# A change to a kernel

A Trainium2 kernel in raw Bass. Each change is traced through the code before it is run; then its result is given, and at the end why.

## The inputs

From the reference program:

~~~python
kernel_name = 'mk_audio_tower_d1_tok_aud1d512_r4_067c72'
~~~

The reference program's inputs, by name, type and shape:

~~~text
x: float32 [32, 40000]
L0_ffn_Wq: float32 [512, 128]
L0_ffn_bq: float32 [512]
L0_ffn_ln_g: float32 [64]
L0_ffn_ln_b: float32 [64]
L0_ffn_keys0: float32 [64, 32]
L0_ffn_keys1: float32 [64, 32]
L0_ffn_expert_down: float32 [4096, 128]
L0_ffn_expert_up: float32 [4096, 128]
~~~

## The kernel

This version passes the check below. Parts that the changes do not touch are left out, as marked.

~~~python
from contextlib import ExitStack
import numpy as np
import concourse.bass as bass
from concourse import mybir
F32 = mybir.dt.float32
BF16 = mybir.dt.bfloat16
U32 = mybir.dt.uint32
ALU = mybir.AluOpType
ACT = mybir.ActivationFunctionType
AX = mybir.AxisListType
D = 128
B, LEN = 32, 40000
NF = LEN // D + 1
TAIL = LEN - (NF - 1) * D
PAIRS = B // 2
PT = 2 * NF
NT = 5
START = [0, 128, 256, 384, PT - 128]
NTILES = PAIRS * NT
CH = [(0, 128), (128, 128), (256, NF - 256)]
H, QD, HALF, KEYS, TOP = 8, 64, 32, 64, 16
CAND = [(0, 1, 16, 0), (1, 1, 8, 16), (2, 2, 5, 24), (4, 4, 3, 34), (8, 8, 1, 46)]
NC = 54
NC8 = 38
FOLD = [(slice(34, 38), 0, 12), (slice(38, 42), 0, 8), (slice(42, 46), 0, 4), (slice(50, 54), 0, 4),
        (slice(46, 50), 1, 4), (slice(32, 34), 1, 12)]
NX, NY = 32, 4
NS = 4
NG, NQ = 4, 32
PICKED = -1000.0
SHIFT = 64.0
BASE = 768.0
RING = [0, 1, 0, 1, 2]
F_USES = [
    ["xT0", "hc0", "xnT0", "S00", "S02", "S11", "O0", "hT0", "P00", "P02", "VT0", "P10", "P12", "VT1", "ST1"],
    ["xT1", "hc1", "xnT1", "S01", "S10", "S12", "O1", "hT1", "P01", "P03", "P11", "P13", "VAR", "ST0"],
]
READ = {"VAR": ("stat_full", 1, 1), "ST0": ("stdT_full", 2, 1), "ST1": ("stdT_full", 2, 2)}
for _b in range(2):
    READ[f"xT{_b}"] = ("xT_copied", 2, _b + 1)
    READ[f"hc{_b}"] = ("hcs_full", 2, _b + 1)
    READ[f"xnT{_b}"] = ("xnT_copied", 2, _b + 1)
    READ[f"O{_b}"] = ("h2c_full", 2, _b + 1)
    READ[f"VT{_b}"] = ("vt_full", 2, _b + 1)
    READ[f"hT{_b}"] = ("hidTn_full", 2, _b + 1)
    for _c in range(3):
        READ[f"S{_b}{_c}"] = ("e_full", 6, 3 * _b + _c + 1)
    for _c in range(4):
        READ[f"P{_b}{_c}"] = ("sq_full", 8, 4 * _b + _c + 1)
def ring_use(k, t):
    return 2 * k + t // 2 if t < NT - 1 else k
def after(eng, sem, value):
    if isinstance(value, int) and value <= 0:
        return
    eng.wait_ge(sem, value)
def exists(k, t, lag):
    return not isinstance(k, int) or 0 <= NT * k + t - lag < NTILES
def build(nc, x, Wq, bq, ln_g, ln_b, keys0, keys1, down, up, ident_d, dct_d, indc_d, sel_d, row8_d, sel3_d, out):
    h2_dram = nc.dram_tensor("h2_scratch", [B * NF, D], F32).ap()
    out_rows = out.rearrange("b f d -> (b f) d")
    ctx = ExitStack()
    with ctx:
        def sb(name, shape, dt=F32):
            return ctx.enter_context(nc.sbuf_tensor(name, shape, dt))
        def pb(name, shape):
            return ctx.enter_context(nc.psum_tensor(name, shape, F32))
        def sem(name):
            return ctx.enter_context(nc.semaphore(name))
        ident = sb("ident", [128, 128])
# ... lines 70 to 81 left out
        WK = sb("WK", [128, 1024])
        bKs = sb("bKs", [81, 1024], BF16)
        WB = indc[:, 4, 24:40]
        Bc2 = sb("Bc2", [128, 16])
        C2 = sb("C2", [128, 2])
        gcol = sb("gcol", [128, 1])
        gsq = sb("gsq", [128, 1])
        bqc = sb("bqc", [128, 4])
        wmean = sb("wmean", [128, H])
        bmean = sb("bmean", [128, H])
        kin = sb("kin", [64, 2, HALF])
        ksq = sb("ksq", [64, 2, HALF])
        kss = sb("kss", [64, 2])
        kxh = sb("kxh", [64, 2])
        ky = sb("ky", [64, 2])
        ka = sb("ka", [64, 2])
        KB = sb("KB", [128, 256])
        DT = sb("DT", [128, 128])
        upR = sb("upR", [128, NY, D])
        xin = sb("xin", [128, 2, 3, D])
        xT = sb("xT", [128, PT])
        hcs = sb("hcs", [128, 2, 3, D + 1])
        xns = sb("xns", [128, 2, 3, D + 1])
        xnT = xT
        E = sb("E", [128, 2, 3, NF])
        h2c = sb("h2c", [128, 2, 3, D])
        h2n = sb("h2n", [128, 2, 3, D])
        hid = sb("hid", [128, 2, 3, D])
        hidTn = sb("hidTn", [128, PT])
        hidT = sb("hidT", [128, NT, 128])
        sq = sb("sq", [128, 4, PT])
        statT = sb("statT", [40, PT])
        rden = sb("rden", [128, 6])
        ss = [sb(f"ss{i}", [128, 6]) for i in (1, 2)]
        sv = [sb(f"sv{i}", [128, 6]) for i in (1, 2)]
        sxh = [sb(f"sxh{i}", [128, 6]) for i in (1, 2)]
        sy = [sb(f"sy{i}", [128, 6]) for i in (1, 2)]
        sa = sb("sa", [128, 40])
        v3 = sb("v3", [128, 40])
        xh3 = sb("xh3", [128, 40])
        y3 = sb("y3", [128, 40])
        std = sb("std", [128, 40])
        sdr = sb("sdr", [128, 40])
        one = sb("one", [128, 40])
        stdin = sb("stdin", [128, NT, 3, 3, 9], BF16)
        stdT = sb("stdT", [81, NT, 128], BF16)
        nA = sb("nA", [128, 80])
        nB = sb("nB", [128, 80])
        nC = sb("nC", [128, 80])
        nw = sb("nw", [128, 80])
        n2 = sb("n2", [128, 80])
        xh4 = sb("xh4", [128, 80])
        na = sb("na", [128, 80])
# ... lines 135 to 159 left out
        alpha = sb("alpha", [128, 3, 2, 128, NQ], BF16)
        WD = sb("WD", [128, 3, 3 * NY, NQ])
        ws = sb("ws", [128, NY, NQ])
        GL = sb("GL", [128, NY, NT, NQ])
        G = sb("G", [128, NY, NQ])
# ... lines 165 to 174 left out
        row8 = spare[0:9, 2560:3072]
        bm1 = spare[0:9, 3072:3584]
        down_in = spare[:, 3584:3712]
        spare1 = alpha[:, 1, :, :, :].rearrange("p a m q -> p (a m q)").bitcast(F32)
        WgN = spare1[:, 0:512].rearrange("p (c d) -> p c d", c=4)
        BmT = spare1[:, 512:548].rearrange("p (c h) -> p c h", c=4)
        tmpb = spare1[:, 1024:1536]
        bkr = spare1[0:9, 1536:2560]
        sel3 = spare1[0:9, 2560:2803]
        WgT = spare1[:, 2880:3392]
        Bm = spare1[0:9, 3392:3904]
        gB = spare1[:, 3904:3968]
        bB = spare1[:, 3968:4032]
        spare2 = alpha[:, 2, :, :, :].rearrange("p a m q -> p (a m q)")
        bk = spare2[0:9, 0:3072].rearrange("p (j n) -> p j n", j=3)
        sel3b = spare2[0:9, 3072:3315].rearrange("p (j n) -> p j n", j=3)
        bsq = spare1[:, 2816:2880]
        SC = pb("SC", [128, 1024])
        U = pb("U", [128, 512])
        EB = pb("EB", [128, 512])
        STE = EB[:, 0:256]
        QB = [pb(f"QB{i}", [128, 512]) for i in range(2)]
        FO = QB[1][:, 384:512]
        FB = [pb(f"FB{i}", [128, 512]) for i in range(2)]
        names = """loaded head_loaded xin_zeroed zeroed wqT_full bmean_full wmean_full wcT_full bqc_in_full gbq_full bm_half bqT_full kss_part
            knewton kn_full kbT_full dT_full weights_ready x_full xT_copied ss1_full
            guess1 guess2 guess3 guess4 kguess newton1 xn_full xnT_copied e_full rden_full h2c_full ss2_full newton2 h2_full
            hid_full hidTn_full sq_full v3_full newton3 std_full stdT_full hidT_full
            inner_full gelu_full gl_full hcs_full scores_full sraw_full eb_full
            rn_steps halves_full vs_full cs_full idxf_full ci_full c2_full zexp_full m_full wexp_full zs_full
            rz_full wz_full y_full st_full w1_full rest1_full w2_full rest2_full w3_full his_full lo_full
            beta_full alpha_full bw_full quads_full wd_full ws_steps g_full gd_full fo_full fin_full
            top_chain cand_chain identb_full wgn_psum wgn_full wk_psum wk_full bk_steps bks_psum bks_full
            wb_steps stat_full vt_full std_steps nrm_steps n2_steps """.split()
        s = {n: sem(n) for n in names}
        h2_stored = [sem(f"h2_stored{b}") for b in range(2)]
        out_stored = [sem(f"out_stored{i}") for i in range(3)]
        res_full = [sem(f"res_full{i}") for i in range(3)]
        f_full = [sem("f0_full"), sem("f1_full")]
        def f_use(name):
            bank = 0 if name in F_USES[0] else 1
            return bank, F_USES[bank].index(name)
        def f_claim(eng, name, j):
            b, i = f_use(name)
            what, per, at = READ[F_USES[b][i - 1]]
            after(eng, s[what], per * (j if i else j - 1) + at)
            return FB[b]
        def f_wait(eng, name, j):
            b, i = f_use(name)
            eng.wait_ge(f_full[b], len(F_USES[b]) * j + i + 1)
            return FB[b]
        def drive(eng, slot, front, late):
            for t in range(-1, NT):
# ... lines 228 to 235 left out
            def pair(k, fronts):
                for t in range(NT):
                    for p in range(4):
                        slot(k, t, p)
                        if fronts > 0:
                            front(k + 1, t, p)
                        if fronts > 1 and t == NT - 1 and p >= 2:
                            front(k + 2, -1, p)
# ... lines 244 to 250 left out
        def _(sp):
# ... lines 252 to 279 left out
            def front(j, t, p):
                if (t, p) == (2, 0):
                    if not isinstance(j, int) or j + 1 < PAIRS:
                        load_x(j + 1)
                if (t, p) in ((2, 1), (2, 2)):
                    b = p - 1
                    row = (2 * j + b) * NF
                    sp.wait_ge(s["h2_full"], 2 * j + b + 1)
                    sp.dma_start(h2_dram[bass.ds(row, 256), :].rearrange("(c p) d -> p c d", c=2),
                                 h2n[:, b, 0:2, :]).then_inc(h2_stored[b], 16)
                    sp.dma_start(h2_dram[bass.ds(row + 256, NF - 256), :],
                                 h2n[0:NF - 256, b, 2, :]).then_inc(h2_stored[b], 16)
# ... lines 292 to 312 left out
            drive(sp, slot, front, lambda t, p: None)
            for i, uses in enumerate((2 * PAIRS, 2 * PAIRS, PAIRS)):
                sp.wait_ge(out_stored[i], 16 * uses + 16)
        @block.tensor
        def _(pe):
            mm = nc.tensor.matmul
            def transposes(name, j, src, rows_done):
                b = int(name[-1])
                bank = f_claim(pe, name, j)
                rows_done()
                for c, (st, n) in enumerate(CH):
                    last = nc.tensor.transpose(bank[:, st:st + n], src[0:n, b, c, 0:D], ident[0:n, 0:n])
                last.then_inc(f_full[f_use(name)[0]], 1)
            def front(j, t, p):
# ... lines 327 to 331 left out
                if (t, p) == (-1, 3):
                    for b in range(2):
                        bank = f_claim(pe, f"hc{b}", j)
                        pe.wait_ge(s["xT_copied"], 2 * j + b + 1)
                        for c, (st, n) in enumerate(CH):
                            last = mm(bank[0:n, 129 * c:129 * c + 129], xT[:, NF * b + st:NF * b + st + n], dct[:],
                                      start=True, stop=True)
                        last.then_inc(f_full[b], 1)
                if (t, p) == (0, 3):
                    for b in range(2):
                        transposes(f"xnT{b}", j, xns, lambda: pe.wait_ge(s["xn_full"], 2 * j + b + 1))
                if (t, p) in ((0, 3), (1, 0)):
                    b = t
                    for c, (st, n) in enumerate(CH):
                        name = f"S{b}{c}"
                        bank = f_claim(pe, name, j)
                        pe.wait_ge(s["xnT_copied"], 2 * j + b + 1)
                        mm(bank[0:n, 0:NF], xnT[:, NF * b + st:NF * b + st + n], xnT[:, NF * b:NF * b + NF],
                           start=True, stop=True).then_inc(f_full[f_use(name)[0]], 1)
                if (t, p) == (1, 1):
                    for b in range(2):
                        bank = f_claim(pe, f"O{b}", j)
                        pe.wait_ge(s["e_full"], 6 * j + 3 * b + 3)
                        for c, (si, ni) in enumerate(CH):
                            for cj, (sj, nj) in enumerate(CH):
                                last = mm(bank[0:ni, 129 * c:129 * c + 129], E[0:nj, b, cj, si:si + ni],
                                          xns[0:nj, b, cj, :], start=(cj == 0), stop=(cj == 2))
# ... lines 359 to 394 left out
            def inner(k):
                pe.wait_ge(s["sraw_full"], NT * k + NT)
                for y in range(NY):
                    at = 160 * y if y < 3 else 512
                    for g in range(NG):
                        w = DT[:, y:128:NY]
                        last = mm(SC[32 * g:32 * g + 32, at:at + 160], w, hidT[:, :, NQ * g:NQ * g + NQ], start=True, stop=True)
                last.then_inc(s["inner_full"], 1)
            def scores(k1, t1):
                pe.wait_ge(s["hidT_full"], k1 + 1)
                pe.wait_ge(s["stdT_full"], 2 * k1 + 2)
                after(pe, s["sraw_full"], NT * k1 + t1)
                after(pe, s["gelu_full"], k1)
                for half in range(2):
                    cols = slice(512 * half, 512 * half + 512)
                    mm(SC[:, cols], hidT[:, t1, :], WK[:, cols], start=True, stop=False)
                    last = mm(SC[:, cols], stdT[:, t1, :], bKs[:, cols], start=False, stop=True)
                last.then_inc(s["scores_full"], 1)
            def rows(src, eye, dst, end):
                for a in range(2):
                    last = mm(dst[:, 128 * a:128 * a + 128], src[:, 16 * a:16 * a + 16, :].rearrange("p c h -> p (c h)"),
                              eye[:], start=(a == 0), stop=False, skip_group_check=True)
                for i, (cells, a, row) in enumerate(FOLD):
                    w = H * (cells.stop - cells.start)
                    last = mm(dst[8 * row:8 * row + w, 128 * a:128 * a + 128],
                              src[:, cells, :].rearrange("p c h -> p (c h)"), eye[:], start=False,
                              stop=(end and i == len(FOLD) - 1), skip_group_check=True)
                return last
            def less(buf, i):
                return mm(U[:, 0:256], minusb[:], wp[:, buf, i, :], start=False, stop=(i == 1), skip_group_check=True)
# ... lines 425 to 463 left out
            def late(t, p):
# ... lines 465 to 470 left out
                if (t, p) == (1, 2):
# ... lines 472 to 478 left out
                    last.then_inc(s["kbT_full"], 1)
                    pe.wait_ge(s["weights_ready"], 5)
                if (t, p) == (1, 3):
                    for c in range(4):
# ... lines 483 to 507 left out
        def _(act):
            A = nc.scalar.activation
            def setup():
                act.wait_ge(s["kbT_full"], 1)
                A(KB[:], SC[:, 0:256], ACT.Copy).then_inc(s["weights_ready"], 1)
                act.wait_ge(s["dT_full"], 1)
                A(DT[:], QB[0][:, 0:128], ACT.Copy).then_inc(s["weights_ready"], 1)
                act.wait_ge(s["bqT_full"], 1)
                A(bqc[:], QB[1][:, 0:4], ACT.Copy).then_inc(s["weights_ready"], 1)
                A(identb[:], ident[:], ACT.Copy).then_inc(s["identb_full"], 1)
                A(minusb[:], ident[:], ACT.Copy, scale=-1.0).then_inc(s["identb_full"], 1)
                act.wait_ge(s["weights_ready"], 5)
                act.wait_ge(s["zeroed"], 2)
                A(sel3b[:].rearrange("p j n -> p (j n)"), sel3[:], ACT.Copy).then_inc(s["identb_full"], 1)
            def guess(p, x_, scale, bias, sem_, value):
                A(p, x_, ACT.Ln, scale=scale, bias=bias).then_inc(sem_, 1)
                act.wait_ge(sem_, value)
                A(p, p, ACT.Exp, scale=-0.5).then_inc(sem_, 1)
            def row_guess(i, j):
                sem_ = s["guess1"] if i == 0 else s["guess2"]
                act.wait_ge(s["ss1_full"] if i == 0 else s["ss2_full"], 2 * j + 2)
                guess(sxh[i][:], ss[i][:], (2.0 * D) ** (2.0 / 3.0) / D, cmin[:, 1:2], sem_, 3 * j + 1)
                A(sv[i][:], ss[i][:], ACT.Identity, bias=cmin[:, 0:1]).then_inc(sem_, 1)
            def squares(dst, src, over, b, done):
                for c, (st, n) in enumerate(CH):
                    last = A(over[0:n, b, c, 0:D], src(c, n), ACT.Square, accum_out=dst[0:n, 3 * b + c:3 * b + c + 1])
                last.then_inc(done, 1)
                return last
            def front(j, t, p):
                if (t, p) == (-1, 3):
                    if j == 0:
                        act.wait_ge(s["zeroed"], 2)
                    for b in range(2):
                        bank = f_wait(act, f"xT{b}", j)
                        A(xT[:, NF * b:NF * b + NF], bank[:, 0:NF], ACT.Copy).then_inc(s["xT_copied"], 1)
                if (t, p) == (0, 0):
                    for b in range(2):
                        bank = f_wait(act, f"hc{b}", j)
                        squares(ss[0], lambda c, n: bank[0:n, 129 * c:129 * c + D], xns, b, s["ss1_full"])
                    row_guess(0, j)
                    for b in range(2):
                        bank = f_wait(act, f"hc{b}", j)
                        after(act, s["h2c_full"], 2 * j + b - 1)
                        A(hcs[:, b, 0:2, :], bank[:, 0:258].rearrange("p (c d) -> p c d", c=2), ACT.Copy)
                        n = CH[2][1]
                        A(hcs[0:n, b, 2, :], bank[0:n, 258:387], ACT.Copy).then_inc(s["hcs_full"], 1)
                if (t, p) == (0, 2):
                    act.wait_ge(s["newton1"], 4 * j + 4)
                    act.wait_ge(s["hcs_full"], 2 * j + 2)
                    for b in range(2):
                        for c, (st, n) in enumerate(CH):
                            last = A(xns[0:n, b, c, 0:D], hcs[0:n, b, c, 0:D], ACT.Copy,
                                     scale=sy[0][0:n, 3 * b + c:3 * b + c + 1])
                        last.then_inc(s["xn_full"], 1)
                if (t, p) == (0, 3):
                    for b in range(2):
                        bank = f_wait(act, f"xnT{b}", j)
                        A(xnT[:, NF * b:NF * b + NF], bank[:, 0:NF], ACT.Copy).then_inc(s["xnT_copied"], 1)
                if (t, p) in ((0, 3), (1, 0)):
                    b = t
                    after(act, s["gl_full"], j - 1)
                    for c, (st, n) in enumerate(CH):
                        name = f"S{b}{c}"
                        bank = f_wait(act, name, j)
                        A(E[0:n, b, c, :], bank[0:n, 0:NF], ACT.Exp, bias=cneg64[0:n, :]).then_inc(s["e_full"], 1)
                if (t, p) == (2, 0):
                    for b in range(2):
                        act.wait_ge(s["h2c_full"], 2 * j + b + 1)
                        squares(ss[1], lambda c, n: h2c[0:n, b, c, :], hid, b, s["ss2_full"])
                    row_guess(1, j)
                    for b in range(2):
                        after(act, h2_stored[b], 32 * j)
                        for c, (st, n) in enumerate(CH):
                            last = A(h2n[0:n, b, c, :], h2c[0:n, b, c, :], ACT.Identity, bias=hcs[0:n, b, c, D:D + 1])
                        last.then_inc(s["h2_full"], 1)
                if (t, p) == (2, 1):
                    act.wait_ge(s["newton2"], 4 * j + 4)
                    for b in range(2):
                        for c, (st, n) in enumerate(CH):
                            last = A(hid[0:n, b, c, :], h2c[0:n, b, c, :], ACT.Copy,
                                     scale=sy[1][0:n, 3 * b + c:3 * b + c + 1])
                        last.then_inc(s["hid_full"], 1)
                if (t, p) == (2, 2):
                    for b in range(2):
                        bank = f_wait(act, f"hT{b}", j)
                        A(hidTn[:, NF * b:NF * b + NF], bank[:, 0:NF], ACT.Copy).then_inc(s["hidTn_full"], 1)
                if (t, p) in ((2, 2), (3, 0)):
                    b = t - 2
                    for c in range(4):
                        bank = f_wait(act, f"P{b}{c}", j)
                        A(sq[:, c, NF * b:NF * b + NF], bank[:, 0:NF], ACT.Square, bias=bqc[:, c:c + 1]
                          ).then_inc(s["sq_full"], 1)
                if (t, p) in ((2, 3), (3, 1)):
                    b = t - 2
                    bank = f_wait(act, f"VT{b}", j)
                    after(act, s["stat_full"], j)
                    A(statT[:, NF * b:NF * b + NF], bank[0:40, 0:NF], ACT.Copy).then_inc(s["vt_full"], 1)
                if (t, p) == (3, 3):
                    act.wait_ge(s["v3_full"], j + 1)
                    guess(xh3[:], v3[:], 2.0 ** (2.0 / 3.0), 0.0, s["guess3"], 2 * j + 1)
                if (t, p) == (4, 0):
                    act.wait_ge(s["hidTn_full"], 2 * j + 2)
                    A(hidT[:, 0:4, :].rearrange("p t c -> p (t c)"), hidTn[:, 0:512], ACT.Copy)
                    A(hidT[:, 4, :], hidTn[:, START[4]:PT], ACT.Copy).then_inc(s["hidT_full"], 1)
                if (t, p) == (4, 0):
                    bank = f_wait(act, "ST0", j)
                    A(stdT[:, 0:4, :], bank[0:81, :].rearrange("p (t c) -> p t c", t=4), ACT.Copy).then_inc(s["stdT_full"], 1)
                    bank = f_wait(act, "ST1", j)
                    A(stdT[:, 4, :], bank[0:81, 0:128], ACT.Copy).then_inc(s["stdT_full"], 1)
            def slot(k, t, p):
                n = NT * k + t
                if p == 0 and exists(k, t, 2):
# ... lines 620 to 623 left out
                    after(act, s["y_full"], n - 2)
                    A(m[:], c2[:], ACT.Relu, scale=-1.0, bias=cpick[:]).then_inc(s["m_full"], 1)
                    after(act, s["wz_full"], n - 2)
                    A(wexp[:], cs[:, buf, :, :], ACT.Exp).then_inc(s["wexp_full"], 1)
                if p == 0 and exists(k, t, 3):
                    buf = RING[(t - 3) % NT]
                    act.wait_ge(s["st_full"], n - 2)
                    after(act, s["bw_full"], n - 4)
                    A(wp[:, buf, 0, :], U[:, 0:256], ACT.Copy).then_inc(s["w1_full"], 1)
                if p == 1 and exists(k, t, 5):
                    act.wait_ge(s["g_full"], n - 4)
                    for g in range(NG):
                        r = slice(32 * g, 32 * g + 32)
                        last = A(Gd[r, :, 32 * g:32 * g + 32], G[r, :, :], ACT.Copy)
                    last.then_inc(s["gd_full"], 1)
                if p == 0 and exists(k, t, 1):
# ... lines 640 to 653 left out
                if p == 3 and t == 0 and exists(k, 0, 0):
                    act.wait_ge(s["n2_steps"], 2 * k + 2)
                    guess(xh4[:], n2[:], 2.0 ** (2.0 / 3.0), 0.0, s["guess4"], 2 * k + 1)
                if p == 3 and t == NT - 1 and exists(k, 0, 0):
                    act.wait_ge(s["gelu_full"], k + 1)
                    after(act, s["g_full"], NT * k)
                    A(GL[:].rearrange("p y t q -> p (y t q)"), GLn, ACT.Copy).then_inc(s["gl_full"], 1)
                if p == 1 and exists(k, t, -1):
                    buf = RING[(t + 1) % NT]
                    act.wait_ge(s["scores_full"], n + 2)
                    after(act, s["halves_full"], n)
                    A(sraw[:, buf, :], SC[:], ACT.Copy).then_inc(s["sraw_full"], 1)
                if p == 1 and exists(k, t, 3):
                    act.wait_ge(s["rest1_full"], n - 2)
                    A(wp[:, RING[(t - 3) % NT], 1, :], U[:, 0:256], ACT.Copy).then_inc(s["w2_full"], 1)
                if p == 2 and exists(k, t, 3):
                    act.wait_ge(s["rest2_full"], n - 2)
                    A(wp[:, RING[(t - 3) % NT], 2, :], U[:, 0:256], ACT.Copy).then_inc(s["w3_full"], 1)
                if exists(k, t, 4):
                    act.wait_ge(s["quads_full"], 4 * (n - 4) + p + 1)
                if p == 3 and exists(k, t, 5):
                    buf = RING[t]
                    act.wait_ge(s["fo_full"], n - 4)
                    act.wait_ge(out_stored[buf], 16 * ring_use(k - 1, t) + 16)
                    A(ofin[:, buf, :], FO, ACT.Copy).then_inc(s["fin_full"], 1)
                if exists(k, t, 4):
                    if p == 0:
                        after(act, s["ws_steps"], 2 * (n - 5))
                    blocks = QB[p % 2][:, 0:384].rearrange("p (u s g) -> p s u g", u=8, g=NG)
                    for g in range(NG):
                        r = slice(32 * g, 32 * g + 32)
                        last = A(WD[r, RING[(t - 4) % NT], :, 8 * p:8 * p + 8], blocks[r, :, :, g], ACT.Copy)
                    last.then_inc(s["wd_full"], 1)
            def late(t, p):
                if (t, p) == (0, 3):
                    act.wait_ge(s["kss_part"], 3)
                    guess(kxh[:], kss[:], 2.0 ** (2.0 / 3.0), 0.0, s["kguess"], 1)
                if (t, p) == (1, 3):
                    setup()
                if (t, p) == (2, 0):
                    act.wait_ge(s["wgn_psum"], 1)
                    A(WgN[:].rearrange("p c d -> p (c d)"), U[:], ACT.Copy)
                    A(BmT[:].rearrange("p c h -> p (c h)"), EB[:, 0:36], ACT.Copy).then_inc(s["wgn_full"], 1)
                if (t, p) == (2, 1):
                    act.wait_ge(s["wk_psum"], 1)
                    A(WK[:], SC[:], ACT.Copy).then_inc(s["wk_full"], 1)
                if (t, p) == (3, 1):
                    act.wait_ge(s["bks_psum"], 1)
                    A(bKs[:], SC[0:81, :], ACT.Copy).then_inc(s["bks_full"], 1)
            drive(act, slot, front, late)
        @block.gpsimd
        def _(pool):
            tt = nc.gpsimd.tensor_tensor
            def step(out_, x_, p, a, lead, sem_, base):
                tt(a, p, p, ALU.mult).then_inc(sem_, 1)
                pool.wait_ge(sem_, base + 1)
                tt(a, a, x_, ALU.mult).then_inc(sem_, 1)
                pool.wait_ge(sem_, base + 2)
                tt(a, lead, a, ALU.subtract).then_inc(sem_, 1)
                pool.wait_ge(sem_, base + 3)
                tt(out_, p, a, ALU.mult).then_inc(sem_, 1)
            def setup():
                nc.gpsimd.memset(xin[:], 0.0).then_inc(s["xin_zeroed"], 1)
                nc.gpsimd.memset(ss[0][:], 1.0)
                nc.gpsimd.memset(ss[1][:], 1.0)
                nc.gpsimd.memset(clead[:], 1.5 * 2.0 ** (1.0 / 3.0))
                nc.gpsimd.memset(crow[:], 1.5 * (2.0 * D) ** (1.0 / 3.0))
                nc.gpsimd.memset(cmin[:, 0:1], D * 1e-5)
                nc.gpsimd.memset(cmin[:, 1:2], 1e-5 * (2.0 * D) ** (2.0 / 3.0))
                nc.gpsimd.memset(one[:], 1.0)
                nc.gpsimd.memset(kp[:], 0.0).then_inc(s["zeroed"], 1)
                nc.gpsimd.memset(xns[:], 1.0)
                nc.gpsimd.memset(stdin[:], 0.0)
                nc.gpsimd.memset(Gd[:], 0.0)
                nc.gpsimd.memset(cneg64[:], -SHIFT)
                nc.gpsimd.memset(cpick[:], PICKED + 1.0)
                for c in range(NS):
                    nc.gpsimd.memset(cdig[:, c:c + 1], BASE - float(NY * NX // NS * c))
                nc.gpsimd.memset(cquart[:], -0.75).then_inc(s["zeroed"], 1)
                pool.wait_ge(s["zeroed"], 2)
                nc.gpsimd.memset(stdin[:, :, 0, :, 8:9], 1.0)
            def late(t, p):
                if (t, p) == (0, 3):
                    pool.wait_ge(s["kss_part"], 3)
                    pool.wait_ge(s["kguess"], 2)
                    step(ky[:], kss[:], kxh[:], ka[:], clead[0:64, 0:2], s["knewton"], 0)
            def front(j, t, p):
                if (t, p) == (0, 2):
                    pool.wait_ge(s["guess1"], 3 * j + 3)
                    step(sy[0][:], sv[0][:], sxh[0][:], sa[:, 0:6], crow[:], s["newton1"], 4 * j)
                if (t, p) == (2, 0):
                    pool.wait_ge(s["guess2"], 3 * j + 3)
                    step(sy[1][:], sv[1][:], sxh[1][:], sa[:, 0:6], crow[:], s["newton2"], 4 * j)
                if (t, p) == (3, 3):
                    pool.wait_ge(s["v3_full"], j + 1)
                    pool.wait_ge(s["guess3"], 2 * j + 2)
                    step(y3[:], v3[:], xh3[:], sa[:], clead[:, 0:40], s["newton3"], 4 * j)
                    pool.wait_ge(s["newton3"], 4 * j + 4)
                    tt(std[:], v3[:], y3[:], ALU.mult).then_inc(s["std_steps"], 1)
                    def parts(i):
                        return stdin[:, :, i, :, 0:H]
                    def thrice(a):
                        return a.rearrange("p (t h) -> p t h", t=NT).unsqueeze(2).to_broadcast([128, NT, 3, H])
                    by_tile = "p (t h) -> p t h"
                    pool.wait_ge(s["std_steps"], 5 * j + 1)
                    tt(parts(0), thrice(std[:]), thrice(one[:]), ALU.mult).then_inc(s["std_steps"], 1)
                    pool.wait_ge(s["std_steps"], 5 * j + 2)
                    tt(sdr[:].rearrange(by_tile, t=NT), std[:].rearrange(by_tile, t=NT), parts(0)[:, :, 0, :],
                       ALU.subtract).then_inc(s["std_steps"], 1)
                    pool.wait_ge(s["std_steps"], 5 * j + 3)
                    tt(parts(1), thrice(sdr[:]), thrice(one[:]), ALU.mult).then_inc(s["std_steps"], 1)
                    pool.wait_ge(s["std_steps"], 5 * j + 4)
                    tt(sdr[:].rearrange(by_tile, t=NT), sdr[:].rearrange(by_tile, t=NT), parts(1)[:, :, 0, :],
                       ALU.subtract).then_inc(s["std_steps"], 1)
                    pool.wait_ge(s["std_steps"], 5 * j + 5)
                    tt(parts(2), thrice(sdr[:]), thrice(one[:]), ALU.mult).then_inc(s["std_full"], 1)
            def half_norms(j):
                def halves(a):
                    return a.rearrange("p (n a) -> p n a", a=2)
                def both(a):
                    return a.unsqueeze(2).to_broadcast([128, 40, 2])
# ... lines 775 to 778 left out
                pool.wait_ge(s["nrm_steps"], 4 * j + 2)
                tt(nw[:], nA[:], nC[:], ALU.add).then_inc(s["nrm_steps"], 1)
                pool.wait_ge(s["nrm_steps"], 4 * j + 3)
                tt(n2[:], nw[:], nB[:], ALU.add).then_inc(s["nrm_steps"], 1)
            def cells(dst, v, done):
                halves = v.rearrange("p (h a) r -> p h a r", a=2)
                for i0, ni, nj, off in CAND:
                    by = "p (j i) h -> p h i j" if i0 == 4 else "p (i j) h -> p h i j"
                    o = dst[:, off:off + ni * nj, :].rearrange(by, i=ni)
                    a0 = halves[:, :, 0, i0:i0 + ni].unsqueeze(3).to_broadcast([128, H, ni, nj])
                    a1 = halves[:, :, 1, 0:nj].unsqueeze(2).to_broadcast([128, H, ni, nj])
                    last = tt(o, a0, a1, ALU.add)
                last.then_inc(done, 1)
            def slot(k, t, p):
                n = NT * k + t
                if p == 0 and exists(k, t, 5):
                    pool.wait_ge(s["wd_full"], 4 * (n - 4))
                    wd = WD[:, RING[t], :, :]
                    tt(ws[:], wd[:, 0:NY, :], wd[:, NY:2 * NY, :], ALU.add).then_inc(s["ws_steps"], 1)
                    pool.wait_ge(s["ws_steps"], 2 * (n - 5) + 1)
                    tt(ws[:], ws[:], wd[:, 2 * NY:3 * NY, :], ALU.add).then_inc(s["ws_steps"], 1)
                    pool.wait_ge(s["ws_steps"], 2 * (n - 5) + 2)
                    pool.wait_ge(s["gl_full"], k)
                    tt(G[:], ws[:], GL[:, :, t, :], ALU.mult).then_inc(s["g_full"], 1)
                if p == 0 and t == 1 and exists(k, t, 0):
                    pool.wait_ge(s["n2_steps"], 2 * k + 2)
                    pool.wait_ge(s["guess4"], 2 * k + 2)
                    step(rn[:], n2[:], xh4[:], na[:], clead[:], s["rn_steps"], 4 * k)
                if p == 0 and exists(k, t, 1):
# ... lines 808 to 846 left out
        def _(dve):
            V = nc.vector
            def heads(ap, n=QD):
                return ap.rearrange("p (h q) -> p h q", q=n)
            def setup():
                dve.wait_ge(s["loaded"], 16 * 17)
                dve.wait_ge(s["zeroed"], 1)
                V.tensor_tensor(ksq[:], kin[:], kin[:], ALU.mult).then_inc(s["kss_part"], 1)
                dve.wait_ge(s["kss_part"], 1)
                V.tensor_reduce(kss[:], ksq[:], AX.X, ALU.add).then_inc(s["kss_part"], 1)
                dve.wait_ge(s["kss_part"], 2)
                V.tensor_scalar(kss[:], kss[:], 1e-24, None, ALU.max).then_inc(s["kss_part"], 1)
                V.tensor_reduce(bmean[:], heads(bqB[:]), AX.X, ALU.add).then_inc(s["bmean_full"], 1)
                dve.wait_ge(s["bmean_full"], 1)
                V.tensor_scalar(bmean[:], bmean[:], 1.0 / QD, None, ALU.mult).then_inc(s["bmean_full"], 1)
                dve.wait_ge(s["bmean_full"], 2)
                V.tensor_tensor(heads(bqB[:]), heads(bqB[:]), bmean[:].unsqueeze(2).to_broadcast([128, H, QD]),
                                ALU.subtract).then_inc(s["bqc_in_full"], 1)
                dve.wait_ge(s["bqc_in_full"], 1)
                V.tensor_tensor(heads(gbq[:]), heads(bqB[:]), gB[:].unsqueeze(1).to_broadcast([128, H, QD]),
                                ALU.mult).then_inc(s["gbq_full"], 1)
                V.tensor_tensor(heads(bm1[:]), heads(sel[:]), bB[0:9, :].unsqueeze(1).to_broadcast([9, H, QD]),
                                ALU.mult)
                dve.wait_ge(s["gbq_full"], 1)
                V.tensor_tensor(Bm[:], row8[:], gbq[0:9, :], ALU.mult).then_inc(s["bm_half"], 1)
                dve.wait_ge(s["bm_half"], 1)
                V.tensor_tensor(Bm[:], Bm[:], bm1[:], ALU.add).then_inc(s["weights_ready"], 1)
                dve.wait_ge(s["wqT_full"], 1)
                V.tensor_reduce(wmean[:], heads(U[:]), AX.X, ALU.add).then_inc(s["wmean_full"], 1)
                dve.wait_ge(s["wmean_full"], 1)
                V.tensor_scalar(wmean[:], wmean[:], 1.0 / QD, None, ALU.mult).then_inc(s["wmean_full"], 1)
                dve.wait_ge(s["wmean_full"], 2)
                V.tensor_tensor(heads(WcT[:]), heads(U[:]), wmean[:].unsqueeze(2).to_broadcast([128, H, QD]),
                                ALU.subtract).then_inc(s["wcT_full"], 1)
                dve.wait_ge(s["wcT_full"], 1)
                V.tensor_tensor(heads(WgT[:]), heads(WcT[:]), gB[:].unsqueeze(1).to_broadcast([128, H, QD]),
                                ALU.mult).then_inc(s["weights_ready"], 1)
                dve.wait_ge(s["knewton"], 4)
                for i in range(4):
                    V.tensor_scalar(kp[:, i, 32 * i:32 * i + 32], kin[:, i % 2, :], ky[:, i % 2:i % 2 + 1], None,
                                    ALU.mult).then_inc(s["kn_full"], 1)
            def front(j, t, p):
                if (t, p) == (1, 3):
                    for b in range(2):
                        bank = f_wait(dve, f"O{b}", j)
                        dve.wait_ge(s["hcs_full"], 2 * j + b + 1)
                        V.reciprocal(rden[:, 3 * b:3 * b + 2], bank[:, 128:258:129])
                        n = CH[2][1]
                        V.reciprocal(rden[0:n, 3 * b + 2:3 * b + 3], bank[0:n, 386:387]).then_inc(s["rden_full"], 1)
                        dve.wait_ge(s["rden_full"], 2 * j + b + 1)
                        for c, (st, n) in enumerate(CH):
                            last = V.scalar_tensor_tensor(out=h2c[0:n, b, c, :], in0=bank[0:n, 129 * c:129 * c + D],
                                                          scalar=rden[0:n, 3 * b + c:3 * b + c + 1], in1=hcs[0:n, b, c, 0:D],
                                                          op0=ALU.mult, op1=ALU.add)
                        last.then_inc(s["h2c_full"], 1)
                if (t, p) == (3, 3):
                    bank = f_wait(dve, "VAR", j)
                    stat = bank[:, 0:40 * NT].rearrange("p (t n) -> p t n", t=NT)
                    V.tensor_scalar(v3[:].rearrange("p (t h) -> p t h", t=NT), stat[:, :, 0:H], 1e-5, None, ALU.add
                                    ).then_inc(s["v3_full"], 1)
                    V.tensor_copy(nA[:].rearrange("p (t n) -> p t n", t=NT), stat[:, :, 8:24])
                    V.tensor_tensor(nB[:].rearrange("p (t n) -> p t n", t=NT), stat[:, :, 24:40],
                                    Bc2[:].unsqueeze(1).to_broadcast([128, NT, 16]), ALU.add).then_inc(s["stat_full"], 1)
            def norms(j):
                dve.wait_ge(s["nrm_steps"], 4 * j + 4)
                after(dve, s["rn_steps"], 4 * j)
                V.scalar_tensor_tensor(out=n2[:], in0=nw[:], scalar=1e-7, in1=n2[:], op0=ALU.mult, op1=ALU.max
                                       ).then_inc(s["n2_steps"], 1)
                dve.wait_ge(s["n2_steps"], 2 * j + 1)
                V.scalar_tensor_tensor(out=n2[:].rearrange("p (n a) -> p n a", a=2),
                                       in0=v3[:].unsqueeze(2).to_broadcast([128, 40, 2]), scalar=1e-24,
                                       in1=n2[:].rearrange("p (n a) -> p n a", a=2), op0=ALU.mult, op1=ALU.max
                                       ).then_inc(s["n2_steps"], 1)
            def digits(k, t):
                n = NT * k + t
                if exists(k, t, 3):
                    old = RING[(t - 3) % NT]
                    dve.wait_ge(s["his_full"], n - 2)
                    after(dve, s["beta_full"], n - 3)
                    V.scalar_tensor_tensor(out=lo[:], in0=STE, scalar=BASE, in1=hi[:, 0, :], op0=ALU.add, op1=ALU.subtract
                                           ).then_inc(s["lo_full"], 1)
                    after(dve, s["quads_full"], 4 * (n - 4))
# ... lines 929 to 938 left out
            def slot(k, t, p):
# ... lines 940 to 969 left out
                if p == 1:
                    sums = exists(k, t, 2)
                    if sums:
                        dve.wait_ge(s["cand_chain"], 31)
                        dve.sem_clear(s["cand_chain"])
                        dve.wait_ge(s["zexp_full"], n - 1)
                        V.tensor_reduce(zs[:], zexp[:], AX.X, ALU.add).then_inc(s["zs_full"], 1)
                    if sums:
                        dve.wait_ge(s["zs_full"], n - 1)
                        after(dve, s["wz_full"], n - 2)
                        V.reciprocal(rz[:], zs[:]).then_inc(s["rz_full"], 1)
                if p == 3:
                    if exists(k, t, 1):
                        buf = RING[(t - 1) % NT]
                        dve.wait_ge(s["cs_full"], n)
                        after(dve, s["wexp_full"], n - 1)
                        chain = s["cand_chain"]
                        for h in range(H):
                            V.max(top[:, h, 0:8], cs[:, buf, h, 0:NC8]).then_inc(chain, 1)
                        for h in range(H):
                            dve.wait_ge(chain, h + 1)
                            V.match_replace(crest[:, h, :], top[:, h, 0:8], cs[:, buf, h, :], PICKED).then_inc(chain, 1)
                        for h in range(H):
                            dve.wait_ge(chain, H + h + 1)
                            V.max(top[:, h, 8:16], crest[:, h, :]).then_inc(chain, 1)
                        for h in range(H):
                            dve.wait_ge(chain, 2 * H + h + 1)
                            V.match_replace(c2[:, :, h], top[:, h, 8:16], crest[:, h, :], PICKED
                                            ).then_inc(chain if h < H - 1 else s["c2_full"], 1)
                    if exists(k, t, 0):
                        dve.wait_ge(s["top_chain"], 79)
                        dve.sem_clear(s["top_chain"])
            def late(t, p):
                if (t, p) == (0, 1):
                    setup()
                if (t, p) == (2, 1):
                    step = s["wb_steps"]
                    V.tensor_tensor(heads(tmpb[:]), heads(WgT[:]), bB[:].unsqueeze(1).to_broadcast([128, H, QD]), ALU.mult
                                    ).then_inc(step, 1)
                    dve.wait_ge(step, 1)
                    V.tensor_reduce(WB, heads(tmpb[:], HALF), AX.X, ALU.add).then_inc(step, 1)
                    dve.wait_ge(step, 2)
                    V.tensor_scalar(WB, WB, 2.0, None, ALU.mult).then_inc(step, 1)
                    V.tensor_tensor(heads(tmpb[:]), heads(gbq[:]), bB[:].unsqueeze(1).to_broadcast([128, H, QD]), ALU.mult
                                    ).then_inc(step, 1)
                    dve.wait_ge(step, 4)
                    V.tensor_reduce(Bc2[:], heads(tmpb[:], HALF), AX.X, ALU.add).then_inc(step, 1)
                    dve.wait_ge(step, 5)
                    V.tensor_scalar(Bc2[:], Bc2[:], 2.0, None, ALU.mult)
                    V.tensor_tensor(bsq[:], bB[:], bB[:], ALU.mult).then_inc(step, 1)
                    dve.wait_ge(step, 6)
                    V.tensor_reduce(C2[:], heads(bsq[:], HALF), AX.X, ALU.add).then_inc(step, 1)
                    V.tensor_tensor(gsq[:], gcol[:], gcol[:], ALU.mult).then_inc(step, 1)
                    dve.wait_ge(step, 8)
                    V.tensor_scalar(indc[:, 0:4, 8:24], indc[:, 0:4, 8:24], gsq[:], None, ALU.mult).then_inc(step, 1)
                if (t, p) == (2, 2):
                    step = s["bk_steps"]
                    dve.wait_ge(s["wk_psum"], 1)
                    for half in range(2):
                        cols = slice(512 * half, 512 * half + 512)
                        src = QB[half][0:9, :]
                        V.tensor_copy(bk[:, 0, cols], src).then_inc(step, 1)
                        dve.wait_ge(step, 4 * half + 1)
                        V.tensor_tensor(bkr[:, cols], src, bk[:, 0, cols], ALU.subtract).then_inc(step, 1)
# ... lines 1034 to 1038 left out
def constants():
    kk = np.arange(D)[:, None].astype(np.float64)
    tt = np.arange(D)[None, :].astype(np.float64)
    basis = np.cos(np.pi * (2.0 * tt + 1.0) * kk / (2.0 * D))
    scale = np.full((D, 1), np.sqrt(2.0 / D))
    scale[0, 0] = np.sqrt(1.0 / D)
    basis = (scale * basis).astype(np.float32).astype(np.float64)
    mean = basis.mean(axis=0, keepdims=True)
    dct = np.concatenate([(basis - mean).T, mean.T], axis=1).astype(np.float32)
# ... lines 1048 to 1063 left out
_INS = ["x", "L0_ffn_Wq", "L0_ffn_bq", "L0_ffn_ln_g", "L0_ffn_ln_b", "L0_ffn_keys0", "L0_ffn_keys1",
        "L0_ffn_expert_down", "L0_ffn_expert_up"]
def kernel(**inputs):
# ... lines 1067 to 1070 left out
    for name, a in [(n, inputs[n]) for n in _INS] + list(constants().items()):
        a = np.ascontiguousarray(a)
        arrays[f"in_{name}"] = a
        args.append(nc.dram_tensor(f"in_{name}", a.shape, mybir.dt.from_np(a.dtype), kind="ExternalInput").ap())
    out = nc.dram_tensor("out_0", (B, NF, D), F32, kind="ExternalOutput").ap()
# ... lines 1076 to 1079 left out
~~~

## The check

Each version is built for the chip and then run in the instruction-level simulator with its race detector on. The run must end, and the outputs must be finite and agree with the reference within bounds. A version can fail by a data race, a semaphore race, a deadlock, NaN or inf, wrong values, a read of memory that it has not written, or a refusal by the build. The simulator fills memory that was never written with NaN and refuses most reads of bytes that still belong to an earlier tile. The race detector takes semaphore waits and drains, with what follows from them, as order. Queue order serves between TensorE's matmuls and transposes, except in the row-tile case below; on another engine it does not order a compute instruction's write after an earlier compute instruction's read, whatever the distance. It also counts as data races, when nothing orders them, two engines on one PSUM bank and 32-partition quadrant, reads included; two matmuls from different row tiles of one tiling mode into one bank and quadrant; and two Pool instructions in which different Q7 cores both read or both write the same 16 partitions, the cores being counted from each operand's start partition. A wait on an engine's compute instruction covers its earlier compute instructions. Most reads of SBUF or PSUM bytes last written under another tensor's name are refused, padding included.

## Change 1, to the kernel above

~~~diff
--- before.py
+++ after.py
@@ -40,7 +40,7 @@
     READ[f"xT{_b}"] = ("xT_copied", 2, _b + 1)
     READ[f"hc{_b}"] = ("hcs_full", 2, _b + 1)
     READ[f"xnT{_b}"] = ("xnT_copied", 2, _b + 1)
-    READ[f"O{_b}"] = ("h2c_full", 2, _b + 1)
+    READ[f"O{_b}"] = ("osc_full", 2, _b + 1)
     READ[f"VT{_b}"] = ("vt_full", 2, _b + 1)
     READ[f"hT{_b}"] = ("hidTn_full", 2, _b + 1)
     for _c in range(3):
@@ -105,6 +105,7 @@
         xnT = xT
         E = sb("E", [128, 2, 3, NF])
         h2c = sb("h2c", [128, 2, 3, D])
+        osc = sb("osc", [128, 2, 3, D])
         h2n = sb("h2n", [128, 2, 3, D])
         hid = sb("hid", [128, 2, 3, D])
         hidTn = sb("hidTn", [128, PT])
@@ -198,7 +199,7 @@
         FB = [pb(f"FB{i}", [128, 512]) for i in range(2)]
         names = """loaded head_loaded xin_zeroed zeroed wqT_full bmean_full wmean_full wcT_full bqc_in_full gbq_full bm_half bqT_full kss_part
             knewton kn_full kbT_full dT_full weights_ready x_full xT_copied ss1_full
-            guess1 guess2 guess3 guess4 kguess newton1 xn_full xnT_copied e_full rden_full h2c_full ss2_full newton2 h2_full
+            guess1 guess2 guess3 guess4 kguess newton1 xn_full xnT_copied e_full rden_full osc_full h2c_full ss2_full newton2 h2_full
             hid_full hidTn_full sq_full v3_full newton3 std_full stdT_full hidT_full
             inner_full gelu_full gl_full hcs_full scores_full sraw_full eb_full
             rn_steps halves_full vs_full cs_full idxf_full ci_full c2_full zexp_full m_full wexp_full zs_full
@@ -570,6 +571,15 @@
                         name = f"S{b}{c}"
                         bank = f_wait(act, name, j)
                         A(E[0:n, b, c, :], bank[0:n, 0:NF], ACT.Exp, bias=cneg64[0:n, :]).then_inc(s["e_full"], 1)
+                if (t, p) == (1, 3):
+                    for b in range(2):
+                        bank = f_wait(act, f"O{b}", j)
+                        act.wait_ge(s["rden_full"], 2 * j + b + 1)
+                        after(act, s["h2_full"], 2 * j + b - 1)
+                        for c, (st, n) in enumerate(CH):
+                            last = A(osc[0:n, b, c, :], bank[0:n, 129 * c:129 * c + D], ACT.Copy,
+                                     scale=rden[0:n, 3 * b + c:3 * b + c + 1])
+                        last.then_inc(s["osc_full"], 1)
                 if (t, p) == (2, 0):
                     for b in range(2):
                         act.wait_ge(s["h2c_full"], 2 * j + b + 1)
@@ -741,6 +751,13 @@
                 if (t, p) == (0, 2):
                     pool.wait_ge(s["guess1"], 3 * j + 3)
                     step(sy[0][:], sv[0][:], sxh[0][:], sa[:, 0:6], crow[:], s["newton1"], 4 * j)
+                if (t, p) == (1, 3):
+                    for b in range(2):
+                        pool.wait_ge(s["osc_full"], 2 * j + b + 1)
+                        pool.wait_ge(s["hcs_full"], 2 * j + b + 1)
+                        tt(h2c[:, b, 0:2, :], osc[:, b, 0:2, :], hcs[:, b, 0:2, 0:D], ALU.add)
+                        n = CH[2][1]
+                        tt(h2c[0:n, b, 2, :], osc[0:n, b, 2, :], hcs[0:n, b, 2, 0:D], ALU.add).then_inc(s["h2c_full"], 1)
                 if (t, p) == (2, 0):
                     pool.wait_ge(s["guess2"], 3 * j + 3)
                     step(sy[1][:], sv[1][:], sxh[1][:], sa[:, 0:6], crow[:], s["newton2"], 4 * j)
@@ -889,16 +906,10 @@
                 if (t, p) == (1, 3):
                     for b in range(2):
                         bank = f_wait(dve, f"O{b}", j)
-                        dve.wait_ge(s["hcs_full"], 2 * j + b + 1)
+                        after(dve, s["h2c_full"], 2 * j + b - 1)
                         V.reciprocal(rden[:, 3 * b:3 * b + 2], bank[:, 128:258:129])
                         n = CH[2][1]
                         V.reciprocal(rden[0:n, 3 * b + 2:3 * b + 3], bank[0:n, 386:387]).then_inc(s["rden_full"], 1)
-                        dve.wait_ge(s["rden_full"], 2 * j + b + 1)
-                        for c, (st, n) in enumerate(CH):
-                            last = V.scalar_tensor_tensor(out=h2c[0:n, b, c, :], in0=bank[0:n, 129 * c:129 * c + D],
-                                                          scalar=rden[0:n, 3 * b + c:3 * b + c + 1], in1=hcs[0:n, b, c, 0:D],
-                                                          op0=ALU.mult, op1=ALU.add)
-                        last.then_inc(s["h2c_full"], 1)
                 if (t, p) == (3, 3):
                     bank = f_wait(dve, "VAR", j)
                     stat = bank[:, 0:40 * NT].rearrange("p (t n) -> p t n", t=NT)
~~~

### Trace

1. Diff, hunk by hunk.
 - `READ["O{b}"]`: the release of the O use of `FB[b]` moves from `h2c_full` to `osc_full`, per 2, at b+1.
 - New SBUF tensor `osc` [128,2,3,128] F32, 3072 bytes per partition.
 - New semaphore name `osc_full`.
 - ACT `front` (1,3): new block waits `f_full`, `rden_full`, `h2_full`; reads `FB[b]` and `rden`; writes `osc`; increments `osc_full`.
 - Pool `front` (1,3): new block waits `osc_full`, `hcs_full`; adds `osc` and `hcs` into `h2c`; increments `h2c_full`.
 - DVE `front` (1,3): the `hcs_full` wait becomes `after(dve, s["h2c_full"], 2 * j + b - 1)`; the self-wait on `rden_full` and three `scalar_tensor_tensor` go.

2. Bank release. `F_USES[0]` has "O0" at 6 and "hT0" at 7; `F_USES[1]` has "O1" before "hT1". `f_claim` for hT0 waits `osc_full` ≥ 2j+1 and for hT1 ≥ 2j+2: j=0 gives 1 and 2, j=7 gives 15 and 16, j=15 gives 31 and 32. ACT increments once per b, so these are exactly the counts. Could PE overwrite the bank while DVE still reads the denominators? ACT waits `rden_full` 2j+b+1 before its read, and that increment sits on the last reciprocal of that b, which covers the earlier one. `osc_full` therefore covers both readers.

3. Bank conflict between DVE and ACT. For b=0, DVE reads `FB[0]`, then ACT reads it after `rden_full` 2j+1. Meanwhile DVE may read `FB[1]` for b=1, a different bank. The PSUM page of the Trainium skill makes same bank and quadrant the collision, reads included; here the same bank is serialised by `rden_full`, so none arises.

4. `rden`, read after write and write after read. Columns 0:3 belong to b=0, 3:6 to b=1. ACT reads rows 0:128 for c=0,1 and 0:57 for c=2 (NF=313, 313-256=57), all just written. Can DVE overwrite `rden` for j+1 while ACT reads for j? DVE waits `h2c_full` ≥ 2j+b-1: at j=0 the values are -1 and 0, skipped; at j=1, 1 and 2; at j=15, 29 and 30. Value 2(j-1)+b+1 is Pool's add for (j-1,b), which waited `osc_full` for it, which follows ACT's read. Ordered.

5. `osc`. ACT writes j after Pool's reads of j-1? The printed wait is `h2_full` 2j+b-1, a count ACT itself raises at (2,0) of j-1; is that enough against Pool? Before those increments ACT executed `act.wait_ge(s["h2c_full"], 2 * j + b + 1)` for that pair, which is incremented by Pool's second add. So Pool's reads precede ACT's new writes. On first use, Pool reads `osc[:, b, 0:2, :]`, both chunks fully written by ACT, and rows 0:57 of chunk 2. No unwritten byte is read.

6. `h2c` write after read. Readers are ACT only: squares, the `h2n` copies at (2,0), and `hid` at (2,1). The last is not counted by `h2_full`. Pool waits `osc_full` of j, an ACT instruction issued after `hid` of j-1 at (2,1); a wait on an engine's compute instruction covers its earlier compute instructions. Closed for j=1 through 15. Writer order is Pool on Pool, same partitions per core, with ACT's chain between.

7. `hcs`. Pool reads after `hcs_full` 2j+b+1, whose increment is on the second copy. ACT rewrites `hcs` at j+1 after `h2c_full` ≥ 2(j+1)+b-1 = 2j+b+1, which now is Pool's add on (j,b): exactly the reader. DVE no longer reads `hcs`, so the dropped wait leaves nothing bare; any DVE work relying on it still has O, through PE's `e_full` wait, after ACT's copies.

8. Waits that used `h2c_full` as a DVE marker. ACT at (2,0) formerly learned that DVE reached (1,3); now ACT waits `rden_full` directly at (1,3), and PE learns through `osc_full`. The order on DVE's earlier work remains. `xns` and `E` of j-1: ACT has now itself waited on O's `f_full`, after PE's reads.

9. Deadlock, steady state. The chain is PE O (1,1) → DVE (1,3) → ACT (1,3) → Pool (1,3) → ACT (2,0). New blocking points: ACT before its slot (k,2,0), Pool before its slot (k,2,0). Does DVE up to slot (k,1,3) need either? Printed DVE waits there include `cs_full` n; `wexp_full` n-1, raised by ACT slot (k,1,0); `zexp_full` n-1; `wz_full` n-2; `his_full` n-2; `quads_full` 4(n-4). ACT's slot (k,1,3) needs `fo_full` n-4, resting on Pool's `g_full` at slot (k,1,0), and `quads_full`. All printed producers sit at or before (1,3). The producers of `cs_full`, `zexp_full`, `wz_full`, `his_full` and `quads_full` are in left-out lines of `slot`.

10. Deadlock, prologue j=0. PE late (1,2) waits `weights_ready` 5, which needs ACT's `setup` at late (1,3). If ACT's front precedes its late, ACT first needs DVE's `rden_full` 1 and 2, hence PE O at (1,1), earlier on PE than late (1,2). DVE's setup at late (0,1) needs `knewton` 4 from Pool late (0,3), before Pool's new wait. No cycle in the printed lines; `drive` is partly left out.

11. Operands. ACT Copy with a [P,1] SBUF `scale` and PSUM input is a form the ScalarE pages allow (per-partition pointer scale, SBUF or PSUM operands). Pool touches only SBUF: `osc`, `hcs`, `h2c`, all F32, start partition 0, so the core split agrees. Innermost 0:D of a 129-wide row is a plain stride. `h2c` = O·rden + `hcs` is the same formula with fp32 steps. One more semaphore is under the 256 on the core, of which some are reserved; 3 KiB more SBUF is small, and the total cannot be formed with tensors left out.

12. Pool neighbours. The adds share no buffer with `step` at (2,0), which uses `sy[1]`, `sv[1]`, `sxh[1]`, `sa`; `guess2` follows `ss2_full`, after the adds. `h2c_full` on the second add covers the first.

13. Weighing: no fault was met. The riskiest new access is Pool's overwrite of `h2c` against ACT's `hid` read of the previous pair; `pool.wait_ge(s["osc_full"], 2 * j + b + 1)` closes it. Residual risk lies in left-out slot lines and the SBUF total. The version is expected to pass.

Verdict before the run: it passes the check (chance of passing: 89 in 100).

### Result

The version failed with a data race.

~~~text
RaceCondition: Single-core race (core 0)
READ(alpha) without proper synchronization with prior op WRITE(alpha) which is DVE instruction #14, but this READ is only synchronized with DVE instructions through #13.
Prior Instruction I-22741 : DVE TensorTensor wait:S[wcT_full]>=1 out=[dt.float32@alpha_set+6976:[[12288, 128], [1, 512]]] in=[dt.float32@WcT_set:[[512, 128], [1, 512]], dt.float32@alpha_set+8000:[[12288, 128], [0, 8], [1, 64]]] op=AluOpType.mult  update:S[weights_ready]++1
Current Instruction I-22753 : DVE TensorTensor out=[dt.float32@alpha_set+5120:[[12288, 128], [1, 512]]] in=[dt.float32@alpha_set+6976:[[12288, 128], [1, 512]], dt.float32@alpha_set+8064:[[12288, 128], [0, 8], [1, 64]]] op=AluOpType.mult  update:S[wb_steps]++1
~~~

## Trying a fix

DVE instruction #14 is the setup multiply that writes `WgT` (byte 6976 lies 2880 floats into `spare1`, plus the `bitcast` offset); it raises `weights_ready`. The current instruction is the first one of DVE `late` (2,1), which reads `WgT` into `tmpb`. Printed setup waits on DVE's own work end at `wcT_full`, raised by #13. Before the change, `dve.wait_ge(s["rden_full"], 2 * j + b + 1)` at `front` (1,3) was a self-wait on a later reciprocal, so it covered #14. The change deleted it with the `scalar_tensor_tensor` that it served, and the new `h2c_full` wait asks for -1 and 0 at j=0, so `after` skips it. A repair must make DVE wait for its setup before `late` (2,1). A `weights_ready` wait would mend this read; the deleted self-wait also restores cover for any other DVE pair, printed or left out.

~~~diff
--- before.py
+++ after.py
@@ -911,4 +911,5 @@
                         n = CH[2][1]
                         V.reciprocal(rden[0:n, 3 * b + 2:3 * b + 3], bank[0:n, 386:387]).then_inc(s["rden_full"], 1)
+                        dve.wait_ge(s["rden_full"], 2 * j + b + 1)
                 if (t, p) == (3, 3):
                     bank = f_wait(dve, "VAR", j)
~~~

Each b raises `rden_full` once, so the wait asks for 2j+b+1 just after DVE raised it, and cannot deadlock. Once it passes, every earlier DVE instruction is covered, #14 included, ahead of `late` (2,1). The work stays split between ACT and Pool. The first race stopped the run in the prologue, so a later cycle through left-out slot lines could still show; the printed waits for `osc`, `h2c`, `hcs` and `rden` hold. Chance of passing: 87 in 100.

The patched version passed the check.

The run confirms that restoring the self-wait closes the race and that no second fault was hidden; the patched version was not run on a chip. It cures the fault and keeps the ACT and Pool split, but for each b DVE again waits out its own reciprocals, order that this race needs only in the prologue. A wait placed before the reader at (2, 1) would be narrower.

Two claims need correcting. "byte 6976" is an fp32 element offset: `alpha[:, 1]` starts at 4096, and 4096 + 2880 = 6976, with no offset from `bitcast`. "any other DVE pair" holds only for pairs with the wait between them.

## Why change 1 failed

The check's rule that a wait on an engine's compute instruction covers its earlier compute instructions decides the case: a self-wait protects more than the operand whose semaphore it names. Before the change, the wait at (1, 3) on DVE's own reciprocals, issued after all of `setup()`, protected `WgT`. The remaining O waits do not replace it, because they rest on PE work at (1, 1), before PE's `weights_ready` wait at (1, 2).

On a chip harm is unlikely (not run): the Trainium skill's VectorE page calls same-engine read-after-write unsafe, but measures that one intervening DVE op removes the staleness. Here the four `kp` writes and the reciprocals intervene.

The trace in hindsight. Step 7's "the dropped wait leaves nothing bare" holds for the `hcs_full` wait that it judges, but that is only one of the two removed waits. The other, DVE's self-wait on `rden_full`, was listed in step 1 and its removal was never judged; step 4 looks only at the `rden` columns. Step 8 added "The order on DVE's earlier work remains", which holds for ACT and PE observing DVE, but not for DVE observing itself. Step 13 was therefore false where it met no fault, and it placed the residual risk in left-out slot lines and the SBUF total, though the racing write, its reader and the deleted wait are all in printed lines.

Step 4 had already noted that the new `h2c_full` wait is skipped at j=0, which is when `late` follows. A search of DVE's printed lines from `WgT` to its reader at (2, 1) for a wait that covers the write would have found only the deleted one.

The counts in steps 2 and 4 recount correctly. The hazards closed on `osc`, `h2c` and `hcs` are not contradicted: the patched version passed with those lines unchanged.

To carry over. When a change deletes a same-engine semaphore wait on an engine other than TensorE, list every earlier read and write on that engine it covered, setup code included, and find another covering wait or an explicit drain before each later access that conflicts: a read or write after a covered write, or a write after a covered read. Check that at the first trip, where a replacement wait with a value of 0 or less may emit nothing.
